# A change to a kernel

A Trainium2 kernel in raw Bass. Each change is traced through the code before it is run; then its result is given, and at the end why.

## The inputs

The reference program's inputs, by name, type and shape:

~~~text
x: float32 [4, 256, 256]
ctx_2048: float32 [4, 256, 256]
mask_BxS2_bk0: bool [4, 256]
L0_attn_Wqkv: float32 [256, 768]
L0_attn_Wo: float32 [256, 256]
L0_ffn_gate_w: float32 [8, 256]
L0_ffn_w1: float32 [8, 176, 256]
L0_ffn_w2: float32 [8, 176, 256]
L0_ffn_w3: float32 [8, 256, 176]
L0_ffn_sw1: float32 [352, 256]
L0_ffn_sw2: float32 [352, 256]
L0_ffn_sw3: float32 [256, 352]
~~~

## The kernel

This version passes the check below. Parts that the changes do not touch are left out, as marked.

~~~python
from contextlib import ExitStack
import concourse.bass as bass
from concourse import mybir
ALU = mybir.AluOpType
ACT = mybir.ActivationFunctionType
AX = mybir.AxisListType
F32 = mybir.dt.float32
F32R = mybir.dt.float32r
BF16 = mybir.dt.bfloat16
FP16 = mybir.dt.float16
U8 = mybir.dt.uint8
P = 128
B, S, C = 4, 256, 256
NT = S // P
KC = C // P
H, DH = 16, 16
PAIRS = H // 2
SLOT = 64
KROWS = 3 * DH
SHIFT = SLOT + KROWS
FILLS = NT * PAIRS
G = 4
NG = H // G
VP = DH + 1
E, I, IS = 8, 176, 352
FT = 14
FE = E * I // P
GT = 512
EPS = 1e-5
NEG = -1e30
ORDER = {
# ... lines 32 to 80 left out
        dn.17 up.20 dn.18 dn.19 up.21 dn.20 up.22 dn.21 up.23 dn.22 up.24 dn.23 up.25 up.26 up.27 dn.24 dn.25 dn.26
        dn.27
    """,
}
def decoder_layer(nc, x, ctx, ctx_t, mask, wqkv, wo, gate, w1, w2, w3, cos, sin, out):
    with ExitStack() as es:
        def sb(name, shape, dt=F32):
            return es.enter_context(nc.sbuf_tensor(name, shape, dt))
        def raw_and_lo(alloc, name, shape):
            with nc.sbuf_tensor(name + "_raw", shape, F32) as raw:
                pass
            return raw, alloc(name + "_lo", shape, F32R)
        attention = ExitStack()
        def sa(name, shape, dt=F32):
            return attention.enter_context(nc.sbuf_tensor(name, shape, dt))
        def sem(name):
            return es.enter_context(nc.semaphore(name))
        comb_dram = nc.dram_tensor("comb_dram", (E, B * S), F32, kind="Internal").ap()
        res = sb("res", [P, B * NT, C])
        gate_raw, gate_lo = raw_and_lo(sb, "gate", [P, KC, E])
        gate_hi = sb("gate_hi", [P, KC, E], F32R)
        w1_raw, w1_lo = raw_and_lo(sb, "w1", [P, KC, FT * P])
        w2_raw, w2_lo = raw_and_lo(sb, "w2", [P, KC, FT * P])
        w1_hi = sb("w1_hi", [P, KC, FT * P], F32R)
        cos_t = sb("cos_t", [P, NT, DH // 2])
        sin_t = sb("sin_t", [P, NT, 2, DH // 2])
        mask_u8 = sb("mask_u8", [P, B, S], U8)
        mask_add = sb("mask_add", [P, B, S], BF16)
        valid = sb("valid", [P, B])
        ident = sb("ident", [P, P])
        ident_b = sb("ident_b", [P, P], BF16)
        causal_b = sb("causal_b", [P, P], BF16)
        earlier = sb("earlier", [P, E, E])
        pw = sb("pw", [P, 2])
        stats = sb("stats", [P, 2, 3, NT, 6])
        mv = sb("mv", [P, 2, 3, NT, 2])
        vare = sb("vare", [P, 2, 3, NT])
        rstd = sb("rstd", [P, 2, 3, NT])
        shift = sb("shift", [P, 2, 3, NT])
        x3_hi = sb("x3_hi", [P, KC, B * S], F32R)
        x3_lo = sb("x3_lo", [P, KC, B * S], F32R)
        xs_max = sb("xs_max", [P, NT])
        xs_neg = sb("xs_neg", [P, NT])
        xs_sum = sb("xs_sum", [P, NT])
        xs_rec = sb("xs_rec", [P, NT])
        xs_coef = sb("xs_coef", [P, NT])
        g_max = sb("g_max", [P, NT])
        g_sub = sb("g_sub", [P, NT, E])
        g_exp = sb("g_exp", [P, NT, E])
        g_sum = sb("g_sum", [P, NT])
        g_rec = sb("g_rec", [P, NT])
        g_p = sb("g_p", [P, NT, E])
        g_gt = sb("g_gt", [P, NT, E, E])
        g_eq = sb("g_eq", [P, NT, E, E])
        g_rank = sb("g_rank", [P, NT, E])
        comb = sb("comb", [P, NT, E])
        comb_t = sb("comb_t", [E, NT, P])
        o_sum = sb("o_sum", [P, NT, H, VP])
        o_rec = sb("o_rec", [P, NT, H, 1])
        tail = sb("tail", [P, NT, C])
        tail_t = sb("tail_t", [P, KC, S])
        wo_s = sb("wo_s", [P, KC, C])
        ctx_s = sb("ctx_s", [P, 2, NT, C])
        ctxt_s = sb("ctxt_s", [P, 2, KC, S])
        wqkv_s = sa("wqkv_s", [P, KC, 3 * C])
        xn1 = sa("xn1", [P, NT, C])
        xt_s = sa("xt_s", [P, KC, S])
        rope_c = sa("rope_c", [P, 2, 2 * H, DH // 2])
        rope_s = sa("rope_s", [P, 2, 2 * H, DH // 2])
        rot = sa("rot", [P, 2, 2 * H, DH])
        stk = sa("stk", [P, 2 * H, SLOT], F32R)
        q_t = sa("q_t", [P, 2, PAIRS, 2, S], F32R)
        k_t = sa("k_t", [P, 2, PAIRS, S], F32R)
        negm = sa("negm", [P, NT, H])
        negm_t = sa("negm_t", [H, NT, P], F32R)
        v_st = sa("v_st", [P, 2, NT, H, 3, VP], BF16)
        prob = sa("prob", [P, 2, 3, 512])
        prob_hi = sa("prob_hi", [P, 2, 3, 512], FP16)
        prob_lo = sa("prob_lo", [P, 2, 3, 512], FP16)
        attention.close()
        w2_hi = sb("w2_hi", [P, KC, FT * P], F32R)
        w3_raw, w3_lo = raw_and_lo(sb, "w3", [P, FT, C])
        w3_hi = sb("w3_hi", [P, FT, C], F32R)
        h_s = sb("h_s", [P, 2, GT])
        h_c = sb("h_c", [P, 2, GT])
        h_hi = sb("h_hi", [P, 2, GT], F32R)
        h_lo = sb("h_lo", [P, 2, GT], F32R)
        comb_b = sb("comb_b", [P, FE, GT])
        bank = [es.enter_context(nc.psum_tensor(f"bank{i}", [P, 512], F32)) for i in range(8)]
        ps_x1, ps_qk, ps_tail, ps_out = bank[0], bank[1], bank[2], bank[7]
        ps_st = [bank[3], bank[4]]
        ps_s = [bank[5], bank[6]]
        h1_bank, h2_bank = [bank[3], bank[4]], [bank[5], bank[6]]
        def y_tile(t):
            return bank[t // 2][:, t % 2 * C:(t % 2 + 1) * C]
        names = """x_in0 x_in1 x_in2 x_in3 w_in wo_in gate_in w1_in w2_in w3_in tab_in mask_in ctx_in0 ctx_in1 ctxt_in0 ctxt_in1
        const zero_ok pool_chain dve_chain gate_ok w12_hi_ok w12_ok w3_hi_ok w3_ok mask_ok
        qk_ps v_ps rope_ok rot_ok v_hi v_mid
        stk_hi stk_lo st_ps st_ok sm_ps sm_max mt_ps mt_ok shift_ok
        s_ps p_exp p_hi p_lo o_ps o_ok on_ok ot_ps oh_ok wo_ps x1_ok
        valid_ok xs_ps xs_ok xp_ok xpt_ps xph_ok ro_ps x2_ok
        lg_ps g_ready g_exp_ok comb_ok ct_ps ct_ok ct_out cb_in h_ps1 h_ps2 hs_ok hg_ok hc_ok hhi_ok hlo_ok
        w3_done y_ps y_ok out_done""".split()
        names += [f"{n}{i}" for n in ("ln_mv", "ln_rstd", "ln_xn", "xnt_ps", "xn_hi_ok") for i in range(3)]
        names += ["xn_lo_ok2"]
        s = {n: sem(n) for n in names}
        block = es.enter_context(nc.Block())
        def up_weights(i):
            parts = ((w1_raw, w1_hi, w1_lo), (w2_raw, w2_hi, w2_lo))[i // UPW]
            return [v[:].rearrange("p k n -> p (k n)")[:, i % UPW * 512:(i % UPW + 1) * 512] for v in parts]
        def halves(a_hi, a_lo, b_hi, b_lo):
            return ((a_hi, b_hi), (a_hi, b_lo), (a_lo, b_hi))
        UPW = FT * P * KC // 512
        CB = sum(1 for e in range(E) for r in range(e * I, (e + 1) * I) if r == e * I or r % P == 0)
        def steps(engine):
            for step in ORDER[engine].split():
                name, number = step.split(".")
                yield name, int(number)
        @block.sync
        def _(sp):
            def load_x(b):
                sp.dma_start(res[:, b * NT:(b + 1) * NT, :],
                             x[b].rearrange("(t p) c -> p t c", p=P)).then_inc(s[f"x_in{b}"], 16)
            def load_ctx(b):
                sp.dma_start(ctxt_s[:, b % 2], ctx_t[b].rearrange("(k p) n -> p k n", p=P))\
                    .then_inc(s[f"ctxt_in{b % 2}"], 16)
                sp.dma_start(ctx_s[:, b % 2], ctx[b].rearrange("(t p) c -> p t c", p=P))\
                    .then_inc(s[f"ctx_in{b % 2}"], 16)
            def load_comb(g):
                sp.wait_ge(s["ct_out"], 16 * (GT // S) * (g + 1))
                for e in range(E):
                    r = e * I
                    while r < (e + 1) * I:
                        j, p0 = divmod(r, P)
                        n = min(P - p0, (e + 1) * I - r)
                        sp.dma_start(comb_b[p0:p0 + n, j, :],
                                     comb_dram[e:e + 1, g * GT:(g + 1) * GT].broadcast_to([n, GT]))\
                            .then_inc(s["cb_in"], 16)
                        r += n
# ... lines 220 to 225 left out
            sp.dma_start(gate_raw[:], gate.rearrange("(k p) n -> p k n", p=P)).then_inc(s["gate_in"], 16)
            sp.dma_start(mask_u8[:], mask[None, :, :].broadcast_to([P, B, S])).then_inc(s["mask_in"], 16)
            for part, b in steps("SP"):
                if part == "mt":
# ... lines 230 to 263 left out
        def _(eng):
            chain = [0]
            def link(ins):
                chain[0] += 1
                ins.then_inc(s["pool_chain"], 1)
                eng.wait_ge(s["pool_chain"], chain[0])
            def split(raw, hi, lo, ok):
                link(eng.tensor_scalar(hi, raw, 1.0, 0.0, ALU.mult, ALU.add))
                eng.tensor_tensor(lo, raw, hi.bitcast(F32), ALU.subtract).then_inc(ok, 1)
            eng.memset(pw[:], -0.5)
            eng.memset(ident_b[:], 0.0)
            eng.memset(causal_b[:], 0.0)
            eng.memset(earlier[:], 1.0)
            link(eng.memset(ident[:], 0.0))
            eng.affine_select(out=ident[:], in_=ident[:], compare_op=ALU.not_equal, fill=1.0, base=0,
                              pattern=[[-1, P]], channel_multiplier=1).then_inc(s["const"], 1)
            def ln_rstd(n, b):
                eng.wait_ge(s[f"ln_mv{n}"], b + 1)
                if b >= 2:
                    eng.wait_ge(s[f"ln_xn{n}"], b - 1)
                link(eng.tensor_scalar(vare[:, b % 2, n, :], mv[:, b % 2, n, :, 1], EPS, None, ALU.add))
                link(eng.tensor_tensor(rstd[:, b % 2, n, :], vare[:, b % 2, n, :], pw[:], ALU.pow))
                link(eng.tensor_tensor(shift[:, b % 2, n, :], mv[:, b % 2, n, :, 0], rstd[:, b % 2, n, :], ALU.mult))
                eng.tensor_scalar(shift[:, b % 2, n, :], shift[:, b % 2, n, :], -1.0, None, ALU.mult).then_inc(s[f"ln_rstd{n}"], 1)
            for part, b in steps("POOL"):
                if part == "ln1":
                    ln_rstd(0, b)
                    if b == 0:
                        eng.affine_select(out=ident_b[:], in_=ident_b[:], compare_op=ALU.not_equal, fill=1.0, base=0,
                                          pattern=[[-1, P]], channel_multiplier=1)
                        eng.affine_select(out=earlier[:], in_=earlier[:], compare_op=ALU.is_gt, fill=0.0, base=0,
                                          pattern=[[1, E], [-1, E]], channel_multiplier=0)
                        eng.affine_select(out=causal_b[:], in_=causal_b[:], compare_op=ALU.is_ge, fill=NEG, base=0,
                                          pattern=[[-1, P]], channel_multiplier=1).then_inc(s["const"], 1)
                elif part == "qk":
# ... lines 299 to 303 left out
                    eng.tensor_tensor(rot[:, n % 2].rearrange("p g (a i) -> p a g i", a=2), rope_c[:], rope_s[:],
                                      ALU.add)\
                        .then_inc(s["rot_ok"], 1)
                elif part == "sh":
# ... lines 308 to 313 left out
                elif part == "tr" and b == 7:
                    eng.wait_ge(s["gate_in"], 16)
                    split(gate_raw[:], gate_hi[:], gate_lo[:], s["gate_ok"])
                    eng.wait_ge(s["mask_in"], 16)
                    eng.tensor_scalar(mask_add[:], mask_u8[:], -1.0, -NEG, ALU.add, ALU.mult).then_inc(s["mask_ok"], 1)
                elif part == "h":
                    eng.wait_ge(s["p_hi"], b + 1)
# ... lines 321 to 336 left out
        def _(act):
            def halves_of(ps):
                return ps[:].rearrange("p (k t) -> p k t", k=KC)
            def xn_hi_copy(n, b, dst):
                act.wait_ge(s[f"xnt_ps{n}"], b + 1)
                act.copy(dst, halves_of(ps_x1 if n == 0 else ps_tail)).then_inc(s[f"xn_hi_ok{n}"], 1)
            def normalise(b, n):
                dst = tail if n else xn1
                act.wait_ge(s[f"ln_rstd{n}"], b + 1)
                if n == 0 and b:
                    act.wait_ge(s["xnt_ps0"], b)
                if n:
                    act.wait_ge(s["ot_ps" if n == 1 else "xpt_ps"], b + 1)
                for t in range(NT):
                    ins = act.activation(dst[:, t, :], res[:, NT * b + t, :], ACT.Identity, bias=shift[:, b % 2, n, t:t + 1],
                                         scale=rstd[:, b % 2, n, t:t + 1])
                ins.then_inc(s[f"ln_xn{n}"], 1)
            for part, b in steps("ACT"):
# ... lines 355 to 389 left out
                    act.copy(stk[:, :, 0:DH], rot[:, n % 2])
                    act.copy(stk[:, 0:H, 2 * DH:3 * DH], rot[:, n % 2, 0:H, :])
                    act.copy(stk[:, H:2 * H, DH:2 * DH], rot[:, n % 2, H:2 * H, :]).then_inc(s["stk_hi"], 1)
                elif part == "tr":
                    n, c = divmod(b, 4)
                    if n // NT >= 2 and n % NT == 0:
                        act.wait_ge(s["s_ps"], 3 * NG * (n // NT - 1))
                    act.wait_ge(s["st_ps"], b + 1)
                    tok = slice(n % NT * P, (n % NT + 1) * P)
                    pairs = slice(4 * (c % 2), 4 * (c % 2) + 4)
                    st = ps_st[c % 2][:].rearrange("p (j q) -> p j q", j=4)
                    if c < 2:
                        act.copy(q_t[0:SLOT, n // NT % 2, pairs, 0, tok], st[0:SLOT])
                        act.copy(q_t[SLOT:SHIFT, n // NT % 2, pairs, 1, tok], st[SLOT:SHIFT]).then_inc(s["st_ok"], 1)
                    else:
                        act.copy(k_t[:, n // NT % 2, pairs, tok], st).then_inc(s["st_ok"], 1)
                elif part == "mt":
                    act.wait_ge(s["mt_ps"], b + 1)
                    if b:
                        act.wait_ge(s["shift_ok"], 16 * b)
                    act.copy(negm_t[:], ps_st[0][0:H, 0:S].rearrange("h (t q) -> h t q", t=NT)).then_inc(s["mt_ok"], 1)
                elif part == "s":
                    g, i = divmod(b, 3)
                    act.wait_ge(s["s_ps"], b + 1)
                    if g >= 2:
                        act.wait_ge(s["p_lo"], g - 1)
                    act.activation(prob[:, g % 2, i, :], ps_s[b % 2][:], ACT.Exp, scale=DH ** -0.5)\
                        .then_inc(s["p_exp"], 1)
                elif part == "h":
                    act.wait_ge(s["p_exp"], 3 * b + 3)
                    if b >= 2:
                        act.wait_ge(s["o_ps"], b - 1)
                    act.copy(prob_hi[:, b % 2], prob[:, b % 2]).then_inc(s["p_hi"], 1)
                elif part == "ot":
                    act.wait_ge(s["ot_ps"], b + 1)
                    act.copy(tail_t[:], halves_of(ps_tail)).then_inc(s["oh_ok"], 1)
                elif part == "t2":
                    xn_hi_copy(1, b, tail_t[:])
                elif part == "xs":
                    act.wait_ge(s["xs_ok"], b + 1)
                    for t in range(NT):
                        act.activation(tail[:, t, :], tail[:, t, :], ACT.Exp, bias=xs_neg[:, t:t + 1],
                                       accum_out=xs_sum[:, t:t + 1]).then_inc(s["xp_ok"], 1)
                elif part == "pt":
                    act.wait_ge(s["xpt_ps"], b + 1)
                    act.copy(tail_t[:], halves_of(ps_tail)).then_inc(s["xph_ok"], 1)
                elif part == "t3":
                    xn_hi_copy(2, b, x3_hi[:, :, b * S:(b + 1) * S])
                elif part == "lg":
                    act.wait_ge(s["g_ready"], b + 1)
                    act.activation(g_exp[:], g_sub[:], ACT.Exp).then_inc(s["g_exp_ok"], 1)
                elif part == "ct":
                    act.wait_ge(s["ct_ps"], b + 1)
                    if b:
                        act.wait_ge(s["ct_out"], 16 * b)
                    act.copy(comb_t[:], ps_tail[0:E, 0:S].rearrange("e (t q) -> e t q", t=NT)).then_inc(s["ct_ok"], 1)
                elif part == "up":
                    m = b
                    act.wait_ge(s["h_ps1"], m + 1)
                    if m >= 2:
                        act.wait_ge(s["hg_ok"], m - 1)
                    act.activation(h_s[:, m % 2], h1_bank[m % 2][:], ACT.Silu).then_inc(s["hs_ok"], 1)
                elif part == "dn":
                    m = b
                    act.wait_ge(s["hc_ok"], m + 1)
                    if m >= 2:
                        act.wait_ge(s["w3_done"], m - 1)
                    act.copy(h_hi[:, m % 2], h_c[:, m % 2]).then_inc(s["hhi_ok"], 1)
        @block.vector
        def _(dve):
            chain = [0]
            def link(ins):
                chain[0] += 1
                ins.then_inc(s["dve_chain"], 1)
                dve.wait_ge(s["dve_chain"], chain[0])
            def moments(b, n):
                if b >= 2:
                    dve.wait_ge(s[f"ln_rstd{n}"], b - 1)
                for t in range(NT):
                    ins = dve.bn_stats(stats[:, b % 2, n, t, :], res[:, NT * b + t, :])
                link(ins)
                for t in range(NT):
                    ins = dve.bn_aggr(mv[:, b % 2, n, t, :], stats[:, b % 2, n, t, :])
                ins.then_inc(s[f"ln_mv{n}"], 1)
            def halves_of(ps):
                return ps[:].rearrange("p (k t) -> p k t", k=KC)
            def maxima(n):
                t, j = divmod(n % FILLS, PAIRS)
                dve.wait_ge(s["sm_ps"], n + 1)
                dve.tensor_reduce(negm[:, t, 2 * j:2 * j + 2],
                                  ps_st[n % 2][:].rearrange("p (r k) -> p r k", r=2)[:, :, 0:P * (t + 1)],
                                  AX.X, ALU.max, negate=True).then_inc(s["sm_max"], 1)
            dve.memset(stk[:, :, KROWS:SLOT].bitcast(F32), 0.0)
            link(dve.memset(v_st[:, :, :, :, :, DH:VP], 0.0))
            dve.memset(v_st[:, :, :, :, 0, DH:VP], 1.0)
            link(dve.memset(stk[:, H:2 * H, KROWS:KROWS + 1].bitcast(F32), 1.0))
            for part, b in steps("DVE"):
                if part == "ln1":
# ... lines 488 to 492 left out
                elif part == "v":
                    dve.wait_ge(s["v_hi"], 2 * b + 1)
                    dve.tensor_tensor(ps_x1[:].rearrange("p (t h d) -> p t h d", t=NT, d=DH),
                                      ps_x1[:].rearrange("p (t h d) -> p t h d", t=NT, d=DH),
                                      v_st[:, b % 2, :, :, 0, 0:DH], ALU.subtract).then_inc(s["v_mid"], 1)
                elif part == "vm":
                    dve.wait_ge(s["v_hi"], 2 * b + 2)
                    dve.tensor_tensor(v_st[:, b % 2, :, :, 2, 0:DH],
                                      ps_x1[:].rearrange("p (t h d) -> p t h d", t=NT, d=DH),
                                      v_st[:, b % 2, :, :, 1, 0:DH], ALU.subtract).then_inc(s["v_mid"], 1)
                elif part == "qk":
                    t, n = b % NT, b
                    if n == 0:
                        dve.wait_ge(s["tab_in"], 32)
                    dve.wait_ge(s["qk_ps"], n + 1)
                    if n:
                        dve.wait_ge(s["rot_ok"], n)
                    qk = ps_qk[:].rearrange("p (a g i) -> p a g i", a=2, i=DH // 2)
                    dve.tensor_tensor(rope_c[:].rearrange("p a g i -> p (a g) i"), qk.rearrange("p a g i -> p (a g) i"),
                                      cos_t[:, t, None, :].broadcast_to([P, 4 * H, DH // 2]), ALU.mult)
                    for a in range(2):
                        ins = dve.tensor_tensor(rope_s[:, a], qk[:, 1 - a],
                                                sin_t[:, t, a, None, :].broadcast_to([P, 2 * H, DH // 2]), ALU.mult)
                    ins.then_inc(s["rope_ok"], 1)
                elif part == "m":
                    if b and b % FILLS == 0:
                        dve.wait_ge(s["mt_ps"], b // FILLS)
                    maxima(b)
                elif part == "pv":
                    g = b % NG
                    dve.wait_ge(s["o_ps"], b + 1)
                    for t in range(NT):
                        heads = o_sum[:, t, G * g:G * (g + 1)]
                        parts = ps_out[:, t * G * 3 * VP:(t + 1) * G * 3 * VP]
                        parts = parts.rearrange("p (h a d) -> p h d a", h=G, a=3)
                        dve.tensor_reduce(heads, parts, AX.X, ALU.add).then_inc(s["o_ok"], 1)
                elif part == "on":
                    if b == 0:
                        dve.wait_ge(s["mask_in"], 16)
                        dve.tensor_reduce(valid[:], mask_u8[:], AX.X, ALU.max).then_inc(s["valid_ok"], 1)
                    dve.wait_ge(s["o_ok"], NT * NG * (b + 1))
                    link(dve.reciprocal(o_rec[:], o_sum[:, :, :, DH:VP]))
                    if b:
                        dve.wait_ge(s["xnt_ps2"], b)
                    dve.tensor_tensor(tail[:].rearrange("p t (h d) -> p t h d", h=H), o_sum[:, :, :, 0:DH],
                                      o_rec[:].broadcast_to([P, NT, H, DH]), ALU.mult)\
                        .then_inc(s["on_ok"], 1)
                elif part == "wo":
                    rb = res[:, NT * b:NT * (b + 1), :]
                    dve.wait_ge(s["wo_ps"], NT * (b + 1))
                    dve.tensor_tensor(rb, ps_tail[:].rearrange("p (t c) -> p t c", t=NT), rb, ALU.add)\
                        .then_inc(s["x1_ok"], 1)
                elif part == "ln2":
                    dve.wait_ge(s["x1_ok"], b + 1)
                    moments(b, 1)
                elif part == "xs":
                    if b == 0:
                        dve.wait_ge(s["mask_ok"], 1)
                    dve.wait_ge(s["xs_ps"], NT * (b + 1))
                    dve.wait_ge(s["xnt_ps1"], b + 1)
                    for t in range(NT):
                        ins = dve.tensor_tensor_reduce(tail[:, t, :], ps_tail[:, t * S:(t + 1) * S], mask_add[:, b, :],
                                                       C ** -0.5, -3e38, ALU.add, ALU.max, xs_max[:, t:t + 1])
                    link(ins)
                    dve.tensor_scalar(xs_neg[:], xs_max[:], -1.0, None, ALU.mult).then_inc(s["xs_ok"], 1)
                elif part == "xc":
                    dve.wait_ge(s["xp_ok"], NT * (b + 1))
                    link(dve.reciprocal(xs_rec[:], xs_sum[:]))
                    dve.wait_ge(s["valid_ok"], 1)
                    link(dve.tensor_scalar(xs_coef[:], xs_rec[:], valid[:, b:b + 1], None, ALU.mult))
                elif part == "ro":
                    dve.wait_ge(s["ro_ps"], NT * (b + 1))
                    for t in range(NT):
                        r1 = res[:, NT * b + t, :]
                        dve.scalar_tensor_tensor(out=r1, in0=ps_tail[:, t * C:(t + 1) * C], scalar=xs_coef[:, t:t + 1],
                                                 in1=r1, op0=ALU.mult, op1=ALU.add).then_inc(s["x2_ok"], 1)
                elif part == "ln3":
                    dve.wait_ge(s["x2_ok"], NT * (b + 1))
                    moments(b, 2)
                elif part == "t3":
                    tok = slice(b * S, (b + 1) * S)
                    dve.wait_ge(s["xn_hi_ok2"], b + 1)
                    dve.tensor_tensor(x3_lo[:, :, tok], halves_of(ps_tail), x3_hi[:, :, tok].bitcast(F32),
                                      ALU.subtract).then_inc(s["xn_lo_ok2"], 1)
                elif part == "lg":
                    dve.wait_ge(s["lg_ps"], NT * (b + 1))
                    if b == 0:
                        dve.wait_ge(s["const"], 2)
                    lg = ps_tail[:, 0:NT * E].rearrange("p (t e) -> p t e", t=NT)
                    link(dve.tensor_reduce(g_max[:], lg, AX.X, ALU.max))
                    dve.tensor_tensor(g_sub[:], lg, g_max[:, :, None].broadcast_to([P, NT, E]), ALU.subtract)\
                        .then_inc(s["g_ready"], 1)
                elif part == "rk":
                    dve.wait_ge(s["g_exp_ok"], b + 1)
                    link(dve.tensor_reduce(g_sum[:], g_exp[:], AX.X, ALU.add))
                    link(dve.reciprocal(g_rec[:], g_sum[:]))
                    link(dve.tensor_tensor(g_p[:], g_exp[:], g_rec[:, :, None].broadcast_to([P, NT, E]), ALU.mult))
                    for t in range(NT):
                        one = g_p[:, t, :, None].broadcast_to([P, E, E])
                        other = g_p[:, t, None, :].broadcast_to([P, E, E])
                        dve.tensor_tensor(g_gt[:, t], other, one, ALU.is_gt)
                        ins = dve.tensor_tensor(g_eq[:, t], other, one, ALU.is_equal)
                    link(ins)
                    for t in range(NT):
                        ins = dve.tensor_tensor(g_eq[:, t], g_eq[:, t], earlier[:], ALU.mult)
                    link(ins)
                    link(dve.tensor_tensor(g_gt[:], g_gt[:], g_eq[:], ALU.add))
                    link(dve.tensor_reduce(g_rank[:], g_gt[:], AX.X, ALU.add))
                    dve.scalar_tensor_tensor(out=comb[:], in0=g_rank[:], scalar=2.0, in1=g_p[:], op0=ALU.is_lt,
                                             op1=ALU.mult).then_inc(s["comb_ok"], 1)
                elif part == "up":
                    m = b
                    g, n = divmod(m, FT)
                    j = (n + FE) % FT
                    dve.wait_ge(s["hs_ok"], m + 1)
                    dve.wait_ge(s["h_ps2"], m + 1)
                    if m >= 2:
                        dve.wait_ge(s["hlo_ok"], m - 1)
                        dve.wait_ge(s["hhi_ok"], m - 1)
                    ins = dve.tensor_tensor(h_c[:, m % 2], h2_bank[m % 2][:], h_s[:, m % 2], ALU.mult)
                    if j >= FE:
                        ins.then_inc(s["hg_ok"], 1)
                        dve.wait_ge(s["hg_ok"], m + 1)
                        dve.sem_inc(s["hc_ok"], 1)
                    else:
                        ins.then_inc(s["hg_ok"], 1)
                        dve.wait_ge(s["cb_in"], 16 * CB * (g + 1))
                        dve.wait_ge(s["hg_ok"], m + 1)
                        dve.tensor_tensor(h_c[:, m % 2], h_c[:, m % 2], comb_b[:, j, :], ALU.mult)\
                            .then_inc(s["hc_ok"], 1)
                elif part == "dn":
                    m = b
                    dve.wait_ge(s["hhi_ok"], m + 1)
                    dve.tensor_tensor(h_lo[:, m % 2], h_c[:, m % 2], h_hi[:, m % 2].bitcast(F32), ALU.subtract)\
                        .then_inc(s["hlo_ok"], 1)
                elif part == "y":
                    for t in range(4):
                        if t < 2:
                            dve.wait_ge(s["y_ps"], b + 1)
                        else:
                            dve.wait_ge(s["w3_done"], FT * (b + 1))
                        dve.tensor_tensor(res[:, 4 * b + t, :], y_tile(t), res[:, 4 * b + t, :], ALU.add)\
                            .then_inc(s["y_ok"], 1)
        @block.tensor
        def _(pe):
            def split_product(dst, lhs_hi, lhs_lo, rhs_hi, rhs_lo, kt=KC):
                for k in range(kt):
                    for i, (a, c) in enumerate(halves(lhs_hi, lhs_lo, rhs_hi, rhs_lo)):
                        ins = pe.matmul(dst, a(k), c(k), start=(k == 0 and i == 0), stop=(k == kt - 1 and i == 2))
                return ins
            def transposes(dst, src):
                for k in range(2):
                    for t in range(NT):
                        ins = pe.transpose(dst[:, k * S + t * P:k * S + (t + 1) * P], src(t, k), ident[:])
                return ins
            def whole_product(dst, lhs, rhs):
                for k in range(KC):
                    ins = pe.matmul(dst, lhs(k), rhs(k), start=(k == 0), stop=(k == KC - 1))
                return ins
            def product(a, w, name):
                for t, dst in enumerate(out_tiles):
                    tok = slice(t * P, (t + 1) * P)
                    whole_product(dst, lambda k: a[:, k, tok], lambda k: w[:, k, :]).then_inc(s[name], 1)
            def row_maxima_scores(b, f):
                n = FILLS * b + f
                if n % FILLS >= 2:
                    pe.wait_ge(s["sm_max"], n - 1)
                t, j = divmod(f, PAIRS)
                bank2 = ps_st[n % 2][:].rearrange("p (r k) -> p r k", r=2)
                for r in range(2):
                    pe.matmul(bank2[:, r], q_t[0:SHIFT, b % 2, j, r, t * P:(t + 1) * P], k_t[0:SHIFT, b % 2, j, :],
                              start=(r == 0), stop=False, skip_group_check=True)
                pe.matmul(bank2[:, :, t * P:(t + 1) * P], ident_b[:],
                          causal_b[:, None, :].broadcast_to([P, 2, P]), start=False, stop=True,
                          skip_group_check=True).then_inc(s["sm_ps"], 1)
            def scores(b, g, i):
                n = 3 * (NG * b + g) + i
                if n >= 2:
                    pe.wait_ge(s["p_exp"], n - 1)
                k0 = 0 if i < 2 else P
                w = 2 * (S - k0)
                for c in range(1 if i < 2 else 2):
                    j = 2 * g + (i if i < 2 else c)
                    pe.matmul(ps_s[n % 2][:, c * w:(c + 1) * w], k_t[0:SHIFT + 1, b % 2, j, k0:k0 + P],
                              q_t[0:SHIFT + 1, b % 2, j, :, k0:S], start=(c == 0), stop=False, skip_group_check=True)
                heads = 2 if i < 2 else G
                diagonal = ps_s[n % 2][:].rearrange("p (h q) -> p h q", h=heads)[:, :, 0:P]
                pe.matmul(diagonal, causal_b[:], ident_b[:, None, :].broadcast_to([P, heads, P]), start=False,
                          stop=True, skip_group_check=True).then_inc(s["s_ps"], 1)
            def values(b, g):
                n = NG * b + g
                pe.wait_ge(s["p_hi"], n + 1)
                pe.wait_ge(s["p_lo"], n + 1)
                if g == 0:
                    pe.wait_ge(s["v_mid"], 2 * (b + 1))
                if n:
                    pe.wait_ge(s["o_ok"], NT * n)
                for t in range(NT):
                    for i in range(G):
                        o = (t * G + i) * 3 * VP
                        parts = [(pr, 0, i // 2, (i % 2) * S + t * P) for pr in (prob_hi, prob_lo)]
                        if t:
                            parts += [(pr, 1, 2, i * P) for pr in (prob_hi, prob_lo)]
                        for m, (pr, kt, blk, q0) in enumerate(parts):
                            ins = pe.matmul(ps_out[:, o:o + 3 * VP], pr[:, g % 2, blk, q0:q0 + P],
                                            v_st[:, b % 2, kt, G * g + i].rearrange("p a d -> p (a d)"),
                                            start=(m == 0), stop=(m == len(parts) - 1))
                ins.then_inc(s["o_ps"], 1)
            def up(m):
                g, n = divmod(m, FT)
                j = (n + FE) % FT
                if m >= 2:
                    pe.wait_ge(s["hg_ok"], m - 1)
                hid = slice(j * P, (j + 1) * P)
                tok = slice(g * GT, (g + 1) * GT)
                for w_hi, w_lo, bk, name in ((w1_hi, w1_lo, h1_bank, "h_ps1"), (w2_hi, w2_lo, h2_bank, "h_ps2")):
                    split_product(bk[m % 2][:], lambda k: w_hi[:, k, hid], lambda k: w_lo[:, k, hid],
                                  lambda k: x3_hi[:, k, tok], lambda k: x3_lo[:, k, tok]).then_inc(s[name], 1)
            def down(m):
                g, n = divmod(m, FT)
                j = (n + FE) % FT
                pe.wait_ge(s["hlo_ok"], m + 1)
                pe.wait_ge(s["hhi_ok"], m + 1)
                if not g:
                    pe.wait_ge(s["w3_ok"], n + 1)
                for t in range(4):
                    if g and n == 0:
                        pe.wait_ge(s["y_ok"], 2 * (t // 2) + 2)
                    tok = slice(t * P, (t + 1) * P)
                    for i, (a, c) in enumerate(halves(h_hi, h_lo, w3_hi, w3_lo)):
                        ins = pe.matmul(y_tile(t), a[:, m % 2, tok], c[:, j, :],
                                        start=(n == 0 and i == 0 and t % 2 == 0), stop=(n == FT - 1 and i == 2),
                                        skip_group_check=True)
                    if n == FT - 1 and t == 1:
                        ins.then_inc(s["y_ps"], 1)
                ins.then_inc(s["w3_done"], 1)
            out_tiles = [ps_tail[:, t * C:(t + 1) * C] for t in range(NT)]
            pe.wait_ge(s["const"], 1)
            for part, b in steps("PE"):
# ... lines 732 to 786 left out
                elif part in ("ot", "t2", "pt", "t3"):
                    ready, n, done = {"ot": ("on_ok", 1, "ot_ps"), "t2": ("ln_xn1", 1, "xnt_ps1"),
                                      "pt": ("xp_ok", NT, "xpt_ps"), "t3": ("ln_xn2", 1, "xnt_ps2")}[part]
                    pe.wait_ge(s[ready], n * (b + 1))
                    if b and part == "ot":
                        pe.wait_ge(s["ct_ok"], b)
                    transposes(ps_tail, lambda t, k: tail[:, t, k * P:(k + 1) * P]).then_inc(s[done], 1)
                elif part == "wo":
                    pe.wait_ge(s["oh_ok"], b + 1)
# ... lines 796 to 805 left out
                elif part == "lg":
                    pe.wait_ge(s["xn_lo_ok2"], b + 1)
                    pe.wait_ge(s["gate_ok"], 1)
                    for t in range(NT):
                        tok = slice((NT * b + t) * P, (NT * b + t + 1) * P)
                        split_product(ps_tail[:, t * E:(t + 1) * E], lambda k: x3_hi[:, k, tok],
                                      lambda k: x3_lo[:, k, tok], lambda k: gate_hi[:, k, :],
                                      lambda k: gate_lo[:, k, :]).then_inc(s["lg_ps"], 1)
                elif part == "ct":
                    pe.wait_ge(s["comb_ok"], b + 1)
                    for t in range(NT):
                        ins = pe.transpose(ps_tail[0:E, t * P:(t + 1) * P], comb[:, t, :], ident[:])
                    ins.then_inc(s["ct_ps"], 1)
                elif part == "up":
# ... lines 820 to 831 left out
def kernel(**inputs):
# ... lines 833 to 839 left out
    def up(w, shared):
        return np.concatenate([w.reshape(E * I, C), shared, np.zeros((hidden - E * I - IS, C), w.dtype)]).T
# ... lines 842 to 854 left out
    args = [nc.dram_tensor(k, v.shape, mybir.dt.from_np(v.dtype), kind="ExternalInput").ap() for k, v in arrays.items()]
    out = nc.dram_tensor("out", (B, S, C), F32, kind="ExternalOutput").ap()
# ... lines 857 to 860 left out
~~~

## The check

Each version is built for the chip and then run in the instruction-level simulator with its race detector on. The run must end, and the outputs must be finite and agree with the reference within bounds. A version can fail by a data race, a semaphore race, a deadlock, NaN or inf, wrong values, a read of memory that it has not written, or a refusal by the build. The simulator fills memory that was never written with NaN and refuses most reads of bytes that still belong to an earlier tile.

## Change 1, to the kernel above

~~~diff
--- before.py
+++ after.py
@@ -119,24 +119,20 @@
         shift = sb("shift", [P, 2, 3, NT])
         x3_hi = sb("x3_hi", [P, KC, B * S], F32R)
         x3_lo = sb("x3_lo", [P, KC, B * S], F32R)
-        xs_max = sb("xs_max", [P, NT])
         xs_neg = sb("xs_neg", [P, NT])
         xs_sum = sb("xs_sum", [P, NT])
-        xs_rec = sb("xs_rec", [P, NT])
-        xs_coef = sb("xs_coef", [P, NT])
+        xs_rec = sb("xs_rec", [P, NT, 2])
+        xs_coef = sb("xs_coef", [P, NT, 2])
         g_max = sb("g_max", [P, NT])
         g_sub = sb("g_sub", [P, NT, E])
-        g_exp = sb("g_exp", [P, NT, E])
         g_sum = sb("g_sum", [P, NT])
         g_rec = sb("g_rec", [P, NT])
-        g_p = sb("g_p", [P, NT, E])
+        g_one = sb("g_one", [P, NT, E])
         g_gt = sb("g_gt", [P, NT, E, E])
-        g_eq = sb("g_eq", [P, NT, E, E])
         g_rank = sb("g_rank", [P, NT, E])
         comb = sb("comb", [P, NT, E])
         comb_t = sb("comb_t", [E, NT, P])
         o_sum = sb("o_sum", [P, NT, H, VP])
-        o_rec = sb("o_rec", [P, NT, H, 1])
         tail = sb("tail", [P, NT, C])
         tail_t = sb("tail_t", [P, KC, S])
         wo_s = sb("wo_s", [P, KC, C])
@@ -168,8 +164,11 @@
         comb_b = sb("comb_b", [P, FE, GT])
         bank = [es.enter_context(nc.psum_tensor(f"bank{i}", [P, 512], F32)) for i in range(8)]
         ps_x1, ps_qk, ps_tail, ps_out = bank[0], bank[1], bank[2], bank[7]
+        o_rec = ps_out[:, NT * G * 3 * VP:NT * G * 3 * VP + NT * H].rearrange("p (t h o) -> p t h o", t=NT, o=1)
         ps_st = [bank[3], bank[4]]
         ps_s = [bank[5], bank[6]]
+        g_exp, g_p = [ps_tail[:, i * NT * E:(i + 1) * NT * E].rearrange("p (t e) -> p t e", t=NT) for i in (1, 2)]
+        g_eq = ps_tail[:, 4 * NT * E:(4 + E) * NT * E].rearrange("p (t e f) -> p t e f", t=NT, e=E)
         h1_bank, h2_bank = [bank[3], bank[4]], [bank[5], bank[6]]
         def y_tile(t):
             return bank[t // 2][:, t % 2 * C:(t % 2 + 1) * C]
@@ -428,7 +427,7 @@
                 elif part == "xs":
                     act.wait_ge(s["xs_ok"], b + 1)
                     for t in range(NT):
-                        act.activation(tail[:, t, :], tail[:, t, :], ACT.Exp, bias=xs_neg[:, t:t + 1],
+                        act.activation(tail[:, t, :], tail[:, t, :], ACT.Exp, scale=-1.0, bias=xs_neg[:, t:t + 1],
                                        accum_out=xs_sum[:, t:t + 1]).then_inc(s["xp_ok"], 1)
                 elif part == "pt":
                     act.wait_ge(s["xpt_ps"], b + 1)
@@ -437,7 +436,7 @@
                     xn_hi_copy(2, b, x3_hi[:, :, b * S:(b + 1) * S])
                 elif part == "lg":
                     act.wait_ge(s["g_ready"], b + 1)
-                    act.activation(g_exp[:], g_sub[:], ACT.Exp).then_inc(s["g_exp_ok"], 1)
+                    act.activation(g_exp, g_sub[:], ACT.Exp).then_inc(s["g_exp_ok"], 1)
                 elif part == "ct":
                     act.wait_ge(s["ct_ps"], b + 1)
                     if b:
@@ -531,11 +530,11 @@
                         dve.wait_ge(s["mask_in"], 16)
                         dve.tensor_reduce(valid[:], mask_u8[:], AX.X, ALU.max).then_inc(s["valid_ok"], 1)
                     dve.wait_ge(s["o_ok"], NT * NG * (b + 1))
-                    link(dve.reciprocal(o_rec[:], o_sum[:, :, :, DH:VP]))
+                    link(dve.reciprocal(o_rec, o_sum[:, :, :, DH:VP]))
                     if b:
                         dve.wait_ge(s["xnt_ps2"], b)
                     dve.tensor_tensor(tail[:].rearrange("p t (h d) -> p t h d", h=H), o_sum[:, :, :, 0:DH],
-                                      o_rec[:].broadcast_to([P, NT, H, DH]), ALU.mult)\
+                                      o_rec.broadcast_to([P, NT, H, DH]), ALU.mult)\
                         .then_inc(s["on_ok"], 1)
                 elif part == "wo":
                     rb = res[:, NT * b:NT * (b + 1), :]
@@ -552,19 +551,18 @@
                     dve.wait_ge(s["xnt_ps1"], b + 1)
                     for t in range(NT):
                         ins = dve.tensor_tensor_reduce(tail[:, t, :], ps_tail[:, t * S:(t + 1) * S], mask_add[:, b, :],
-                                                       C ** -0.5, -3e38, ALU.add, ALU.max, xs_max[:, t:t + 1])
-                    link(ins)
-                    dve.tensor_scalar(xs_neg[:], xs_max[:], -1.0, None, ALU.mult).then_inc(s["xs_ok"], 1)
+                                                       -C ** -0.5, 3e38, ALU.add, ALU.min, xs_neg[:, t:t + 1])
+                    ins.then_inc(s["xs_ok"], 1)
                 elif part == "xc":
                     dve.wait_ge(s["xp_ok"], NT * (b + 1))
-                    link(dve.reciprocal(xs_rec[:], xs_sum[:]))
+                    link(dve.reciprocal(xs_rec[:, :, 0], xs_sum[:]))
                     dve.wait_ge(s["valid_ok"], 1)
-                    link(dve.tensor_scalar(xs_coef[:], xs_rec[:], valid[:, b:b + 1], None, ALU.mult))
+                    link(dve.tensor_scalar(xs_coef[:, :, 0], xs_rec[:, :, 0], valid[:, b:b + 1], None, ALU.mult))
                 elif part == "ro":
                     dve.wait_ge(s["ro_ps"], NT * (b + 1))
                     for t in range(NT):
                         r1 = res[:, NT * b + t, :]
-                        dve.scalar_tensor_tensor(out=r1, in0=ps_tail[:, t * C:(t + 1) * C], scalar=xs_coef[:, t:t + 1],
+                        dve.scalar_tensor_tensor(out=r1, in0=ps_tail[:, t * C:(t + 1) * C], scalar=xs_coef[:, t, 0:1],
                                                  in1=r1, op0=ALU.mult, op1=ALU.add).then_inc(s["x2_ok"], 1)
                 elif part == "ln3":
                     dve.wait_ge(s["x2_ok"], NT * (b + 1))
@@ -584,21 +582,18 @@
                         .then_inc(s["g_ready"], 1)
                 elif part == "rk":
                     dve.wait_ge(s["g_exp_ok"], b + 1)
-                    link(dve.tensor_reduce(g_sum[:], g_exp[:], AX.X, ALU.add))
+                    link(dve.tensor_reduce(g_sum[:], g_exp, AX.X, ALU.add))
                     link(dve.reciprocal(g_rec[:], g_sum[:]))
-                    link(dve.tensor_tensor(g_p[:], g_exp[:], g_rec[:, :, None].broadcast_to([P, NT, E]), ALU.mult))
-                    for t in range(NT):
-                        one = g_p[:, t, :, None].broadcast_to([P, E, E])
-                        other = g_p[:, t, None, :].broadcast_to([P, E, E])
-                        dve.tensor_tensor(g_gt[:, t], other, one, ALU.is_gt)
-                        ins = dve.tensor_tensor(g_eq[:, t], other, one, ALU.is_equal)
-                    link(ins)
-                    for t in range(NT):
-                        ins = dve.tensor_tensor(g_eq[:, t], g_eq[:, t], earlier[:], ALU.mult)
-                    link(ins)
-                    link(dve.tensor_tensor(g_gt[:], g_gt[:], g_eq[:], ALU.add))
+                    dve.tensor_tensor(g_one[:], g_exp, g_rec[:, :, None].broadcast_to([P, NT, E]), ALU.mult)
+                    link(dve.tensor_tensor(g_p, g_exp, g_rec[:, :, None].broadcast_to([P, NT, E]), ALU.mult))
+                    one = g_one[:, :, :, None].broadcast_to([P, NT, E, E])
+                    other = g_p[:, :, None, :].broadcast_to([P, NT, E, E])
+                    dve.tensor_tensor(g_gt[:], other, one, ALU.is_gt)
+                    link(dve.tensor_tensor(g_eq, other, one, ALU.is_equal))
+                    link(dve.tensor_tensor(g_eq, g_eq, earlier[:, None].broadcast_to([P, NT, E, E]), ALU.mult))
+                    link(dve.tensor_tensor(g_gt[:], g_gt[:], g_eq, ALU.add))
                     link(dve.tensor_reduce(g_rank[:], g_gt[:], AX.X, ALU.add))
-                    dve.scalar_tensor_tensor(out=comb[:], in0=g_rank[:], scalar=2.0, in1=g_p[:], op0=ALU.is_lt,
+                    dve.scalar_tensor_tensor(out=comb[:], in0=g_rank[:], scalar=2.0, in1=g_p, op0=ALU.is_lt,
                                              op1=ALU.mult).then_inc(s["comb_ok"], 1)
                 elif part == "up":
                     m = b
@@ -685,6 +680,8 @@
                 pe.wait_ge(s["p_lo"], n + 1)
                 if g == 0:
                     pe.wait_ge(s["v_mid"], 2 * (b + 1))
+                    if b:
+                        pe.wait_ge(s["on_ok"], b)
                 if n:
                     pe.wait_ge(s["o_ok"], NT * n)
                 for t in range(NT):
~~~

### Trace

1. The diff, hunk by hunk.
 - SBUF: `xs_max`, `g_exp`, `g_p`, `g_eq`, `o_rec` go; `g_one` comes; `xs_rec` and `xs_coef` gain a last dim of 2.
 - PSUM views: `o_rec` in bank 7; `g_exp`, `g_p`, `g_eq` in bank 2 (`ps_tail`).
 - ACT `xs`: `scale=-1.0`. ACT `lg`: output is the PSUM view.
 - DVE `on`: reciprocal goes to PSUM and is multiplied from there.
 - DVE `xs`: scale `-C ** -0.5`, init `3e38`, `ALU.min`, accumulator straight into `xs_neg`; a link and the negation removed.
 - DVE `xc`, `ro`: strided `xs_rec`, `xs_coef`.
 - DVE `rk`: product written twice (`g_one`, `g_p`); compares over both `t` at once.
 - PE `values`: for `b > 0`, `g == 0`, a wait on `on_ok >= b`.

2. Column bounds. Bank 7: NT\*G\*3\*VP = 2\*4\*3\*17 = 408, so matmuls use columns 0..407. `o_rec` takes 408..439, inside 512. Bank 2: logits take 0..15, `g_exp` 16..31, `g_p` 32..47, `g_eq` 64..191 (2\*8\*8 = 128). No overlap. The elements are fp32, which meets the 4-byte rule for ScalarE and VectorE writes.

3. Do PE and DVE meet in bank 7? Columns are disjoint, but the Trainium skill's PSUM page says two engines on one bank and quadrant collide even at disjoint columns. For b=0, `on` waits `o_ok >= 8`. The eighth increment follows the reduce of g=3, which waited `o_ps >= 4`, so all matmuls of the batch have finished. The next PE write is `values(1, 0)`. Its old wait `o_ok >= 8` alone would let it run beside the reciprocal; the new `on_ok >= 1` fires on the multiply, the last reader of `o_rec`. For b=3 the wait is `on_ok >= 3`, set by `on(2)`. For g=1..3, `on(b)` cannot have started, since it needs o_ok = 8(b+1). The collision is shut out for every batch. The y tiles use banks 0 and 1 only.

4. Can the new PE wait deadlock? `on(b-1)` reads the single `o_sum`, which DVE's `pv` for (b, 0) overwrites, so `on(b-1)` must stand earlier in DVE's queue. `values(b, 1)` already waits for `o_ok >= 2(4b+1)`, hence for DVE's `pv(b, 0)` and hence for `on(b-1)`. PE thus already depended on `on(b-1)` one group later. The dependency moves forward by at most the PE work between groups 0 and 1. A cycle needs something `on(b-1)` awaits, such as `t3` of b-2, to sit in that stretch. The ORDER lists for it are left out, so this is a residual possibility, with no printed line that produces it.

5. `on` operands: the reciprocal reads SBUF `[P,2,16,1]` and writes PSUM of the same shape; the product has one PSUM input, broadcast along the last dim. The link orders the write before the read.

6. Who else touches bank 2 while the gate uses it? DVE `lg` waits `lg_ps >= 2(b+1)`, so PE's logit products are done. `g_sub` increments `g_ready` on completion; ACT writes `g_exp` only after `g_ready >= b+1`. DVE `rk` waits `g_exp_ok >= b+1`, so ACT has left the bank. PE `ct` waits `comb_ok >= b+1`, carried by the final `scalar_tensor_tensor` that reads `g_p`. Then ACT copies `comb_t`, and the next `ot` waits `ct_ok`. First trip: lg_ps 2, g_ready 1, g_exp_ok 1, comb_ok 1; last trip: 8, 4, 4, 4. Could another batch's ps_tail part slip between `lg` and `ct`? The next batch's chain opens with `ot`, whose `if b` wait needs the preceding `ct_ok`. The `wo`, `xs` and `ro` PE bodies are partly left out, though their DVE consumers place them within the same chain.

7. Does any `rk` instruction read two tensors from PSUM? The second would read as zeros. `g_exp` × `g_rec`: one. Compares: `other` is `g_p` in PSUM, `one` is `g_one` in SBUF. `g_eq` × `earlier`: one. `g_gt + g_eq`: one. Last: `g_rank` SBUF, `g_p` PSUM. The extra copy `g_one` is what keeps the compares legal. Both copies come from the same operands at fp32, so equality comparisons keep their meaning.

8. Are four-dim operands accepted? `other` has free steps (8, 0, 1), not mergeable, so three free dims. The Pool line writing `rot` as `p a g i` also has three unmergeable free dims on `tensor_tensor`, and the Trainium skill's scalar-operand page gives three 3-D patterns to that layout. Shapes agree at `[P,2,8,8]`.

9. Links in `rk`: `g_one` is unlinked, but the following linked `g_p` is behind it on the FIFO VectorE queue, whose wait precedes the compares. Does `g_gt` have the same cover? The link on `g_eq` closes it, then two further links precede the rank reduce. `earlier` is covered by `const >= 2` at the first `lg`.

10. `xs` algebra, taking the call as scale·(in0 + in1). Old: v = (s + mask)/16, xs_neg = -max v, exp(v + xs_neg). New: tail = -v, xs_neg = min(-v) = -max v, and ACT computes exp(-tail + xs_neg), identical. A fully masked row gives about 6.25e28 - 6.25e28, near 0, so exp is finite; `valid` zeroes it. If scale multiplied only in0 the sign of the mask would break; the printed lines do not state the formula, and the argument order fits the first reading. The init 3e38 is above every -v.

11. Removed negation: its link existed because it read `xs_max`. Now the last reduce carries `xs_ok`, and t=0 precedes it on the FIFO queue. One increment per batch remains, matching ACT's `xs_ok >= b+1`. Overwriting `xs_neg` next batch follows `xs_ps`, which lies behind ACT's `xp_ok` and PE's `pt`.

12. `xc` writes column 0 of both tensors and `ro` reads `xs_coef[:, t, 0:1]`, `[P,1]`, column 0 only; unwritten column 1 is never read. SBUF shrinks; the removed tensors all precede the attention overlay, so the overlay moves as one.

13. Forecast: no printed line yields a fault. The riskiest access is `o_rec` in bank 7 beside the next batch's matmuls, closed by `pe.wait_ge(s["on_ok"], b)`. Residual doubt lies in the unseen order around that wait and in the scale formula of the reduce. A pass is expected.

Verdict before the run: it passes the check (chance of passing: 82 in 100).

### Result

The version passed the check. It also gave the right result on a Trainium2 chip.

## Why change 1 passed

A near version was refused by the build:

~~~text
AssertionError: tensor_tensor: in0 and in1 cannot both be in PSUM; an instruction reads at most one non-scalar input from PSUM (copy one to SBUF first)
  line 852, in kernel: decoder_layer(nc, *args, out)
  line 456, in decoder_layer: @block.vector
  line 589, in _: dve.tensor_tensor(g_gt, other, one, ALU.is_gt)
~~~

From that version to this one:

~~~diff
--- before.py
+++ after.py
@@ -128,4 +128,6 @@
         g_sum = sb("g_sum", [P, NT])
         g_rec = sb("g_rec", [P, NT])
+        g_one = sb("g_one", [P, NT, E])
+        g_gt = sb("g_gt", [P, NT, E, E])
         g_rank = sb("g_rank", [P, NT, E])
         comb = sb("comb", [P, NT, E])
@@ -167,6 +169,5 @@
         ps_s = [bank[5], bank[6]]
         g_exp, g_p = [ps_tail[:, i * NT * E:(i + 1) * NT * E].rearrange("p (t e) -> p t e", t=NT) for i in (1, 2)]
-        g_gt, g_eq = [ps_tail[:, (i * E + 4) * NT * E:(i * E + 4 + E) * NT * E]
-                      .rearrange("p (t e f) -> p t e f", t=NT, e=E) for i in (0, 1)]
+        g_eq = ps_tail[:, 4 * NT * E:(4 + E) * NT * E].rearrange("p (t e f) -> p t e f", t=NT, e=E)
         h1_bank, h2_bank = [bank[3], bank[4]], [bank[5], bank[6]]
         def y_tile(t):
@@ -584,12 +585,13 @@
                     link(dve.tensor_reduce(g_sum[:], g_exp, AX.X, ALU.add))
                     link(dve.reciprocal(g_rec[:], g_sum[:]))
+                    dve.tensor_tensor(g_one[:], g_exp, g_rec[:, :, None].broadcast_to([P, NT, E]), ALU.mult)
                     link(dve.tensor_tensor(g_p, g_exp, g_rec[:, :, None].broadcast_to([P, NT, E]), ALU.mult))
-                    one = g_p[:, :, :, None].broadcast_to([P, NT, E, E])
+                    one = g_one[:, :, :, None].broadcast_to([P, NT, E, E])
                     other = g_p[:, :, None, :].broadcast_to([P, NT, E, E])
-                    dve.tensor_tensor(g_gt, other, one, ALU.is_gt)
+                    dve.tensor_tensor(g_gt[:], other, one, ALU.is_gt)
                     link(dve.tensor_tensor(g_eq, other, one, ALU.is_equal))
                     link(dve.tensor_tensor(g_eq, g_eq, earlier[:, None].broadcast_to([P, NT, E, E]), ALU.mult))
-                    link(dve.tensor_tensor(g_gt, g_gt, g_eq, ALU.add))
-                    link(dve.tensor_reduce(g_rank[:], g_gt, AX.X, ALU.add))
+                    link(dve.tensor_tensor(g_gt[:], g_gt[:], g_eq, ALU.add))
+                    link(dve.tensor_reduce(g_rank[:], g_gt[:], AX.X, ALU.add))
                     dve.scalar_tensor_tensor(out=comb[:], in0=g_rank[:], scalar=2.0, in1=g_p, op0=ALU.is_lt,
                                              op1=ALU.mult).then_inc(s["comb_ok"], 1)
~~~

The change moves the gate's scratch into PSUM bank 2, where it could most easily have broken: a VectorE instruction may take at most one tensor input from PSUM. The PSUM page of the Trainium skill states the rule (a second PSUM input reads as zeros, with no error), and the build's message enforces it.

The near version built both `one` and `other` from `g_p`, a view of `ps_tail`, so `dve.tensor_tensor(g_gt, other, one, ALU.is_gt)` had two PSUM inputs and was refused. Its `g_gt` was in PSUM too, so the later sum of `g_gt` and `g_eq` would have broken the same rule; that line was not reached.

Here `dve.tensor_tensor(g_one[:], g_exp, ...)` writes a second copy of the probabilities to SBUF, `one` is taken from `g_one`, and `g_gt` is an SBUF tensor. Each compare, the `earlier` product, the sum and the final `scalar_tensor_tensor` then read one PSUM tensor. Both copies come from the same fp32 operands, so the tie test still works.

The other new PSUM tenant, `o_rec` in columns 408 to 439 of bank 7, is kept from the next batch's matmuls by `pe.wait_ge(s["on_ok"], b)`.

The trace in hindsight. The forecast was right. Step 7 decided it: it counted PSUM inputs per instruction and named `g_one` as what keeps the compares legal. Step 3 closed bank 7. Recounted: 408 matmul columns, `o_rec` to 439, `g_eq` 64 to 191, and `o_ok` 8 per batch all hold.

Step 12 holds: "the removed tensors all precede the attention overlay" holds by the printed allocation order, and SBUF does shrink, since `g_eq` alone frees 512 bytes per partition against 64 for `g_one` and 16 more for the wider pair. 

Steps 4 and 6 rested partly on left-out lines (ORDER and PE bodies), and step 10 on a guessed formula, scale times the sum. The pass settles the deadlock doubt and, by the right values, the formula.

To carry over. When VectorE scratch moves into PSUM, list both tensor inputs of every instruction that reads it and check that at most one is in PSUM, broadcast views of one tensor included; then check that a wait keeps other engines out of the bank.
